# Start-up of the pipelined attention loop rewritten as straight-line code on all five engines, with the first query projection in its own PSUM bank

A Trainium2 kernel in raw Bass, reviewed for correctness before it was run.

## The reference

~~~python
import numpy as np
import jax
import jax.numpy as jnp
def _softmax(x, axis=-1):
    return jax.nn.softmax(x, axis=axis)
def _gelu(x):
    return jax.nn.gelu(x, approximate=True)
def _silu(x):
    return jax.nn.silu(x)
def _sigmoid(x):
    return jax.nn.sigmoid(x)
def _layernorm(x, axis=-1, eps=1e-05):
    m = jnp.mean(x, axis=axis, keepdims=True)
    v = jnp.var(x, axis=axis, keepdims=True)
    return (x - m) / jnp.sqrt(v + eps)
def _scatter_add(tgt, idx, src, axis=0):
    return tgt.at[idx].add(src)
def _segment_sum(src, seg, n):
    return jax.ops.segment_sum(src, seg, n)
kernel_name = 'mk_flamingo_gated_d1_seqx_r4_a8939d'
def setup_inputs(seed: int=0):
    np.random.seed(seed)
    _w = jnp.asarray
    def _rec_inputs():
        import jax
        import jax.numpy as jnp
        _rk = jax.random.key(seed)
        x = 7.22e-05 + 1 * jax.random.normal(jax.random.fold_in(_rk, 1), (16, 128, 256), jnp.float32)
        _lenS = 128 - jax.random.randint(jax.random.fold_in(_rk, 7), (16,), 0, max(1, 128 // 4) + 1, jnp.int32)
        _lenS2 = 128 - jax.random.randint(jax.random.fold_in(_rk, 8), (16,), 0, max(1, 128 // 4) + 1, jnp.int32)
        _ctx_768P = jax.random.normal(jax.random.fold_in(_rk, 11), (16, 16, 192), jnp.float32)
        _ctx_768c = jax.random.dirichlet(jax.random.fold_in(_rk, 511), 0.3 * jnp.ones((16,), jnp.float32), (16, 128))
        _ctx_768t = jnp.einsum('bsk,bkd->bsd', _ctx_768c, _ctx_768P)
        _ctx_768t = _ctx_768t * jax.lax.rsqrt(jnp.mean(jnp.square(_ctx_768t)) + 1e-12) * 0.953939
        ctx_768 = 2.09791e-05 + 1.00001 * (_ctx_768t + 0.3 * jax.random.normal(jax.random.fold_in(_rk, 611), (16, 128, 192), jnp.float32))
        _validS = jnp.arange(128)[None, :] < _lenS[:, None]
        _validS2 = jnp.arange(128)[None, :] < _lenS2[:, None]
        _causal = jnp.tril(jnp.ones((128, 128), dtype=bool))
        mask_BxS_bk0 = jnp.logical_not(jnp.broadcast_to(_validS[:, :], (16, 128)))
        _g = jax.random.normal(jax.random.fold_in(_rk, 9001), (2, 1), jnp.float32)
        _g = jnp.sign(_g) * jnp.maximum(jnp.abs(_g), 1.0) + (_g == 0) * 1.0
        g_xattn = _g[0]
        g_ffn = _g[1]
        return (x, ctx_768, mask_BxS_bk0, g_xattn, g_ffn)
    x, ctx_768, mask_BxS_bk0, g_xattn, g_ffn = _rec_inputs()
    def _L0_xattn_setup():
        import jax, jax.numpy as jnp
        import numpy as np
        NUM_HEADS = 16
        key = jax.random.key(seed)
        k1, k2, k3, k4, k5 = jax.random.split(key, 5)
        B, N, C = (4, 512, 256)
        N2, Cy = (256, 192)
        x = jax.random.normal(k1, (B, N, C), dtype=jnp.float32)
        y = jax.random.normal(k2, (B, N2, Cy), dtype=jnp.float32)
        pad_mask = jax.random.randint(k3, (B, N), 0, 2).astype(jnp.bool_)
        Wq = jax.random.normal(k4, (C, C), dtype=jnp.float32) * C ** (-0.5)
        Wkv = jax.random.normal(k5, (2 * C, Cy), dtype=jnp.float32) * Cy ** (-0.5)
        return {'x': x, 'y': y, 'pad_mask': pad_mask, 'Wq': Wq, 'Wkv': Wkv}
    _L0_xattn_all = _L0_xattn_setup()
    _L0_xattn_in = {k: v for k, v in _L0_xattn_all.items() if k in ('Wq', 'Wkv')}
    del _L0_xattn_all
    def _L0_ffn_setup():
        import jax, jax.numpy as jnp
        import numpy as np
        E = 8
        TOPK = 2
        H = 256
        I = 256
        ISH = I * 2
        B, S = (2, 256)
        key = jax.random.key(seed)
        ks = jax.random.split(key, 7)
        s = 0.02
        return {'hidden_states': jax.random.normal(ks[0], (B, S, H), jnp.float32), 'w_router': jax.random.normal(ks[1], (H, E), jnp.float32) * s, 'fc1_w': jax.random.normal(ks[2], (E, H, 2 * I), jnp.float32) * s, 'fc2_w': jax.random.normal(ks[3], (E, I, H), jnp.float32) * s, 'gate_w': jax.random.normal(ks[4], (H, ISH), jnp.float32) * s, 'up_w': jax.random.normal(ks[5], (H, ISH), jnp.float32) * s, 'down_w': jax.random.normal(ks[6], (ISH, H), jnp.float32) * s}
    _L0_ffn_all = _L0_ffn_setup()
    _L0_ffn_in = {k: v for k, v in _L0_ffn_all.items() if k in ('w_router', 'fc1_w', 'fc2_w', 'gate_w', 'up_w', 'down_w')}
    del _L0_ffn_all
    return {'x': x, 'ctx_768': ctx_768, 'mask_BxS_bk0': mask_BxS_bk0, 'g_xattn': g_xattn, 'g_ffn': g_ffn, 'L0_xattn_Wq': _L0_xattn_in['Wq'], 'L0_xattn_Wkv': _L0_xattn_in['Wkv'], 'L0_ffn_w_router': _L0_ffn_in['w_router'], 'L0_ffn_fc1_w': _L0_ffn_in['fc1_w'], 'L0_ffn_fc2_w': _L0_ffn_in['fc2_w'], 'L0_ffn_gate_w': _L0_ffn_in['gate_w'], 'L0_ffn_up_w': _L0_ffn_in['up_w'], 'L0_ffn_down_w': _L0_ffn_in['down_w']}
def reference(x, ctx_768, mask_BxS_bk0, g_xattn, g_ffn, L0_xattn_Wq, L0_xattn_Wkv, L0_ffn_w_router, L0_ffn_fc1_w, L0_ffn_fc2_w, L0_ffn_gate_w, L0_ffn_up_w, L0_ffn_down_w):
    import jax
    import jax.numpy as jnp
    def _L0_xattn_ref(x, y, pad_mask, Wq, Wkv):
        import jax, jax.numpy as jnp
        import numpy as np
        NUM_HEADS = 16
        B, N, C = x.shape
        N2 = y.shape[1]
        H = NUM_HEADS
        d = C // H
        scale = d ** (-0.5)
        q = (x @ Wq.T).reshape(B, N, H, d).transpose(0, 2, 1, 3)
        kv = (y @ Wkv.T).reshape(B, N2, 2, H, d).transpose(2, 0, 3, 1, 4)
        k, v = (kv[0], kv[1])
        attn = jnp.einsum('bhnd,bhmd->bhnm', q * scale, k)
        attn = jnp.where(pad_mask[:, None, :, None], attn, jnp.float32(-1000000000.0))
        attn = jax.nn.softmax(attn, axis=-1)
        out = jnp.einsum('bhnm,bhmd->bhnd', attn, v)
        return out.transpose(0, 2, 1, 3).reshape(B, N, C)
    def _L0_ffn_ref(hidden_states, w_router, fc1_w, fc2_w, gate_w, up_w, down_w):
        import jax, jax.numpy as jnp
        import numpy as np
        E = 8
        TOPK = 2
        H = 256
        I = 256
        ISH = I * 2
        B, S = (2, 256)
        orig_shape = hidden_states.shape
        x = hidden_states.reshape(-1, orig_shape[-1])
        logits = x @ w_router
        top_logits, top_idx = jax.lax.top_k(logits, TOPK)
        scores = jax.nn.softmax(top_logits, axis=-1)
        flat_idx = top_idx.reshape(-1)
        sorted_idx = jnp.argsort(flat_idx)
        permuted = x[sorted_idx // TOPK]
        eid = flat_idx[sorted_idx]
        out_perm = jnp.zeros((permuted.shape[0], orig_shape[-1]), x.dtype)
        for e in range(E):
            m = (eid == e).astype(x.dtype)[:, None]
            h1 = permuted * m @ fc1_w[e]
            proj, gate = jnp.split(h1, 2, axis=-1)
            out_perm = out_perm + jax.nn.silu(proj) * gate @ fc2_w[e]
        unperm = jnp.zeros_like(out_perm).at[sorted_idx].set(out_perm)
        moe_out = (unperm.reshape(-1, TOPK, orig_shape[-1]) * scores[:, :, None]).sum(axis=1)
        moe_out = moe_out.reshape(orig_shape)
        shared = jax.nn.silu(hidden_states @ gate_w) * (hidden_states @ up_w) @ down_w
        return moe_out + shared
    x = x + jnp.tanh(g_xattn[0]) * _L0_xattn_ref(_layernorm(x, axis=-1), ctx_768, mask_BxS_bk0, L0_xattn_Wq, L0_xattn_Wkv)
    x = x + jnp.tanh(g_ffn[0]) * _L0_ffn_ref(_layernorm(x, axis=-1), L0_ffn_w_router, L0_ffn_fc1_w, L0_ffn_fc2_w, L0_ffn_gate_w, L0_ffn_up_w, L0_ffn_down_w)
    return x
_drawn_inputs = setup_inputs
def setup_inputs(seed=0):
    import zlib
    import numpy as np
    out = dict(_drawn_inputs(seed))
    spreads = {}
    factors = {'L0_ffn_w_router': 6.186,
     'L0_ffn_fc1_w': 5.336,
     'L0_ffn_fc2_w': 5.33,
     'L0_ffn_gate_w': 2.735,
     'L0_ffn_up_w': 2.711,
     'L0_ffn_down_w': 2.695}
    for name, (base, spread) in spreads.items():
        noise = np.random.default_rng([zlib.crc32(name.encode()), seed]).standard_normal(out[name].shape)
        drawn = base * np.exp(spread * noise) if base else spread * noise
        out[name] = jnp.asarray(drawn.astype(out[name].dtype))
    for name, factor in factors.items():
        out[name] = (out[name] * factor).astype(out[name].dtype)
    return out
~~~

## The kernel before

This version passed the check below.

Parts that the change does not touch are left out, as marked.

~~~python
from contextlib import ExitStack
import numpy as np
import concourse.bass as bass
from concourse import mybir
ALU = mybir.AluOpType
ACT = mybir.ActivationFunctionType
F32 = mybir.dt.float32
F32R = mybir.dt.float32r
BF16 = mybir.dt.bfloat16
I32 = mybir.dt.int32
U32 = mybir.dt.uint32
U8 = mybir.dt.uint8
AX_X = mybir.AxisListType.X
P = 128
HEADS = 16
HD = 16
PIECES = 6
VW = 32
NV = 96
K_ROWS = [(0, 0), (0, 1), (0, 2), (1, 3), (1, 4), (2, 5)]
Q_ROWS = [(0, 0), (0, 3), (0, 5), (1, 1), (1, 4), (2, 2)]
TURN = 8
CLAMPED = "the tables are clamped to this range on the chip"
HEAD = 5
EPS = 1e-5
TWO_ONES = float(np.array([0x3F803F80], np.uint32).view(np.float32)[0])
# ... lines 27 to 36 left out
def build_program(nc, x, ctx_t, mask, gates, wq, wk, wv, w_router, fc1, fc2, gate_w, up_w, down_w, out):
    T, D = x.shape
    B = T // P
    G = B // 2
    TG = 2 * P
    KC = ctx_t.shape[0]
    E = w_router.shape[2]
    FI = fc1.shape[2] // 2
    ISH = gate_w.shape[2]
    R = T + P
    NULL_ROW = E * R
    NT = (2 * T + E * (P - 1)) // P
    ROW = D + 2
    CH = 4
    NCH = B // CH
    NJ = ISH // P
    xs = nc.dram_tensor("dispatched", (NULL_ROW + P, ROW), F32, kind="Internal").ap()
    ys = nc.dram_tensor("expert_rows", (2 * T, D), F32, kind="Internal").ap()
# ... lines 55 to 57 left out
    with ExitStack() as es:
        start = {}
        def sb(name, shape, dt=F32):
            start[name] = (nc.sbuf_base + 31) // 32 * 32
            return es.enter_context(nc.sbuf_tensor(name, shape, dt))
        def over(name, place, shape, words=0):
            return nc.alloc_sbuf_tensor_at(name, shape, F32R, offset=start[place] + 4 * words)
        def sem(name):
            return es.enter_context(nc.semaphore(name))
# ... lines 67 to 181 left out
        sil = pf[:, o0:o0 + 2 * FI].rearrange("p (r c) -> p r c", r=2)
        o0 += 2 * FI
        act = pf[:, o0:o0 + 2 * FI].rearrange("p (r c) -> p r c", r=2)
        o0 += 2 * FI
        act_hi, act_lo = over("act_hi", "probs", [P, 2, 2, P], o0), over("act_lo", "sig_0", [P, 2, 2, P], 4 * P)
        y_out = v_s[:, :, :, :].rearrange("p a b c -> p (a b c)")[:, 0:4 * D].rearrange("p (r c) -> p r c", r=4)
        dst_u = slot_u[:, 0, :]
        ps = es.enter_context(nc.psum_tensor("ps", [P, 8, 512], F32))
        ps_s = ps[:, 0:2, :].rearrange("p b (h t) -> p (b h) t", h=4)
        ps_t = ps[:, 2:4, :].rearrange("p b (h t) -> p (b h) t", h=4)
        ps_o = ps[:, 4, :]
        ps_kq = ps[:, 5, :]
        ps_v = ps[:, 6, :]
        ps_c = ps[:, 7, :]
        ps_x = ps_c.rearrange("p (k t) -> p k t", k=2)
        ps_m = ps_c[0:3 * HEADS, 256:256 + P // 2].bitcast(BF16)
        sums_0 = [ps[:, 5 + t // 2, D * (t % 2):D * (t % 2) + D] for t in range(CH)]
        sums = [ps[:, 4 + t, 0:D] for t in range(CH)]
        names = """x_in0 x_in1 x_rest ctx_in0 ctx_in1 wq_in wk_in wv_in kones_ok small_in wr_in ffn_in fc1_in fc2_in
            const_ok tanh_ok gates_done zero_row_ok v_ones_ok wr_ok
            ln1_var rs1_ok nm_ok xn_ok xnt_done xnt_ok k_done q_done v_done v_ok
            k1_ok k2_ok k3_ok q1_ok q2_ok q3_ok kr_ok qr_ok qst0 qst1 kst0 kst1
            s_done00 s_done01 s_done10 s_done11 max_ok00 max_ok01 max_ok10 max_ok11 pieces_ok0 pieces_ok1
            maxt_done0 maxt_done1 maxt_ok0 maxt_ok1 rows_in0 rows_in1
            st_done00 st_done01 st_done10 st_done11 probs_ok00 probs_ok01 probs_ok10 probs_ok11
# ... lines 207 to 214 left out
        S = {n: sem(n) for n in names}
# ... lines 216 to 255 left out
        STEPS = G + 6
        BANKS_0 = [(5, 6), (0, 1)]
        BANKS_1 = [(2, 3), (0, 1)]
        def live(g):
            return 0 <= g < G
        def expert_steps(eng, body, load=None):
            def run(i, c, n):
                values = load(i, c, n) if load else None
# ... lines 264 to 272 left out
        def _(sp):
            sp.dma_start(x_all[:, 0:2, :], x_view[:, 0:2, :]).then_inc(x_in0, 16)
            def load_ctx(g):
                if g >= 2:
                    sp.wait_ge(k_done, g - 1)
                    sp.wait_ge(v_done, g - 1)
                sp.dma_start(ctx_s[:, g % 2], ctx_t[:, :, TG * g:TG * g + TG]).then_inc(ctx_in[g % 2], 16)
            def stack_free(g):
                if g >= 2:
                    for j in range(2):
                        for h in range(2):
                            sp.wait_ge(st_done[j][h], g - 1)
            def stack_k(g, piece):
                sp.wait_ge(k_ok[piece], g + 1)
                for p, row in K_ROWS:
                    if p == piece:
                        sp.dma_start(k_st[row:PIECES * HD:PIECES, g % 2].rearrange("p h t -> p (h t)"),
                                     k_pc[:, p, :]).then_inc(kst[g % 2], 16)
            def stack_q(g, piece):
                sp.wait_ge(q_ok[piece], g + 1)
                for p, row in Q_ROWS:
                    if p == piece:
                        sp.dma_start(q_st[row:PIECES * HD:PIECES, g % 2].rearrange("p h t -> p (h t)"),
                                     q_pc[:, p, :]).then_inc(qst[g % 2], 16)
            def max_rows(g, j):
                sp.wait_ge(maxt_ok[j], g + 1)
                if g >= 2:
                    sp.wait_ge(st_done[j][0], g - 1)
                    sp.wait_ge(st_done[j][1], g - 1)
                sp.dma_start(q_st[PIECES * HD:PIECES * HD + 3, g % 2, :, P * j:P * j + P],
                             mx_t[:, j, :]).then_inc(rows_in[j], 16)
            for s in range(STEPS):
                if live(s - 3):
                    max_rows(s - 3, 0)
                if live(s - 2):
                    stack_q(s - 2, 0)
                    stack_q(s - 2, 1)
                    stack_q(s - 2, 2)
                if live(s - 3):
                    max_rows(s - 3, 1)
                if live(s):
                    load_ctx(s)
                if s == 0:
                    sp.dma_start(mask_u[:, :], mask).then_inc(small_in, 16)
                    sp.dma_start(gate_r[:, :], gates).then_inc(small_in, 16)
                    sp.dma_start(wv_s[:, :, :], wv).then_inc(wv_in, 16)
                    sp.dma_start(x_all[:, 2:4, :], x_view[:, 2:4, :]).then_inc(x_in1, 16)
                    sp.wait_ge(wr_ok, 1)
                    sp.dma_start(wr_s[:, :, 0:E], w_router).then_inc(wr_in, 16)
                    sp.dma_start(x_all[:, 4:B, :], x_view[:, 4:B, :]).then_inc(x_rest, 16)
                if live(s - 1):
                    stack_free(s - 1)
                    stack_k(s - 1, 0)
                    stack_k(s - 1, 1)
                    stack_k(s - 1, 2)
            sp.wait_ge(zero_row_ok, 1)
            sp.wait_ge(table_ok, 1)
            pads = nc.values_load_multi_w_load_instructions(
                pad_i[0:1, :], engines=[mybir.EngineType.SP], min_val=0, max_val=NULL_ROW - P)[1]
            for e in range(E):
                sp.dma_start(xs[bass.ds(pads[e], P), :], zrow[:, :]).then_inc(pad_out, 16)
            first = nc.values_load_multi_w_load_instructions(
# ... lines 335 to 339 left out
            def first_rows(i, c, n):
                at = base_i[0:1, c:c + n] if isinstance(i, int) else base_i[0:1, bass.ds(i * TURN + c, n)]
                return nc.values_load_multi_w_load_instructions(
                    at, engines=[mybir.EngineType.SP], min_val=0, max_val=NULL_ROW,
                    skip_runtime_bounds_check_because=CLAMPED)[1]
            def load_tile(t, row):
                r = t.c % 4
                if t.since(4):
                    sp.wait_ge(xst_done, t.n(-3))
                    sp.wait_ge(dst_ok, t.n(-3))
                sp.dma_start(xs_in[:, r, :], xs[bass.ds(row, P), :]).then_inc(tile_in[r], 16)
            expert_steps(sp, load_tile, lambda i, c, n: first if c == 0 else first_rows(i, c, n))
            for r in range(4):
                sp.wait_ge(ysc[r], 16 * len(range(r, NT, 4)))
            for c in range(NCH):
# ... lines 355 to 360 left out
                sp.dma_start(out_view[:, CH * (c - 2):CH * (c - 1), :],
                             x_all[:, CH * (c - 2):CH * (c - 1), :]).then_inc(out_done, 16)
            sp.wait_ge(y_added, NCH - 1)
            sp.dma_start(out_view[:, B - 2 * CH:B - CH, :], x_all[:, B - 2 * CH:B - CH, :]).then_inc(out_done, 16)
            for t in range(CH):
                sp.wait_ge(base_ok, B - CH + t + 1)
                sp.dma_start(out_view[:, B - CH + t, :], x_all[:, B - CH + t, :]).then_inc(out_done, 16)
            sp.wait_ge(out_done, 16 * (NCH - 1 + CH))
        @block.gpsimd
        def _(pool):
            nc.gpsimd.memset(wr_s[:, :, :], 0.0).then_inc(wr_ok, 1)
            nc.gpsimd.memset(ident[:, :], 0.0).then_inc(pool_link, 1)
            nc.gpsimd.memset(ident_b[:, :], 0.0).then_inc(pool_link, 1)
            nc.gpsimd.memset(before[:, :], 1.0).then_inc(pool_link, 1)
            nc.gpsimd.memset(tri_f[:, :, :], 1.0).then_inc(pool_link, 1)
            nc.gpsimd.memset(mhalf[:, :], -0.5).then_inc(pool_link, 1)
            pool.wait_ge(pool_link, 5)
            nc.gpsimd.affine_select(out=ident[:, :], in_=ident[:, :], compare_op=ALU.not_equal, fill=1.0,
                                    base=0, pattern=[[-1, P]], channel_multiplier=1).then_inc(const_ok, 1)
            nc.gpsimd.affine_select(out=ident_b[:, :], in_=ident_b[:, :], compare_op=ALU.not_equal, fill=1.0,
                                    base=0, pattern=[[-1, P]], channel_multiplier=1).then_inc(const_ok, 1)
            nc.gpsimd.affine_select(out=before[:, :], in_=before[:, :], compare_op=ALU.is_gt, fill=0.0,
                                    base=0, pattern=[[1, P]], channel_multiplier=-1).then_inc(const_ok, 1)
            nc.gpsimd.affine_select(out=tri_f[:, :, :], in_=tri_f[:, :, :], compare_op=ALU.is_ge, fill=0.0,
                                    base=0, pattern=[[1, 8], [-1, 8]], channel_multiplier=0).then_inc(const_ok, 1)
            nc.gpsimd.iota(e_i[:, :], pattern=[[1, 8]], base=0, channel_multiplier=0).then_inc(const_ok, 1)
            nc.gpsimd.iota(t_i[:, :], pattern=[[1, NT]], base=0, channel_multiplier=0).then_inc(const_ok, 1)
            nc.gpsimd.iota(dest_i[:, :], pattern=[[-2, 2], [-1, 2]], base=2 * T,
                           channel_multiplier=-2 * B).then_inc(const_ok, 1)
            nc.gpsimd.memset(zrow[:, :], 0.0).then_inc(zero_row_ok, 1)
            pool.wait_ge(zero_row_ok, 1)
            nc.gpsimd.dma_start(xs[NULL_ROW:NULL_ROW + P, :], zrow[:, :]).then_inc(scat[1], 16)
            def power1(b0, b1, count):
                pool.wait_ge(ln1_var, count)
                nc.gpsimd.tensor_tensor(rs1[:, b0:b1], ve1[:, b0:b1], mhalf[:, b0:b1], ALU.pow).then_inc(rs1_ok, 1)
            def power2(g, j):
                pool.wait_ge(ln2_var[j], g + 1)
                nc.gpsimd.tensor_tensor(rs2[:, g % 2, j:j + 1], ve2[:, g % 2, j:j + 1], mhalf[:, 0:1],
                                        ALU.pow).then_inc(rs2_ok[j], 1)
            def dispatch(g):
                pool.wait_ge(slots_ok, g + 1)
                pool.wait_ge(w_ok, g + 1)
                pool.wait_ge(dup_ok[0], g + 1)
                pool.wait_ge(dup_ok[1], g + 1)
                for m in range(4):
                    nc.gpsimd.indirect_dma_start(
                        xs, bass.IndirectOffsetOnAxis(slot_u[:, g % 2, m:m + 1], 0), row_s[:, g % 2, m, :], None,
                        bounds_check=NULL_ROW + P - 1, oob_is_err=False).then_inc(scat[g % 2], 16)
            def third(g, taken, rest, second, out, ready):
                pool.wait_ge(second, g + 1)
                if g:
                    pool.wait_ge(taken[(g - 1) % 2], 96 * ((g - 1) // 2 + 1))
                nc.gpsimd.tensor_tensor(out[:, 2, :], rest, out[:, 1, :], ALU.subtract).then_inc(ready, 1)
            power1(0, 2, 1)
            power1(2, 4, 2)
            for s in range(STEPS):
                if live(s - 3):
                    power2(s - 3, 0)
                if live(s - 5):
                    dispatch(s - 5)
                if live(s - 3):
                    power2(s - 3, 1)
                if live(s):
                    third(s, kst, k_rest, k_ok[1], k_pc, k_ok[2])
                if s == 0:
                    power1(4, B, 3)
                if live(s):
                    third(s, qst, q_rest, q_ok[1], q_pc, q_ok[2])
            def low_half(low, w, high):
                nc.gpsimd.tensor_tensor(low, w, high.bitcast(F32), ALU.subtract).then_inc(low_ok, 1)
            def scatter(t):
                r = t.c % 4
                tiles = held(pool, t.n(1))
                pool.wait_ge(pool_link, 5)
                pool.wait_ge(y_ok, tiles)
                pool.wait_ge(dst_ok, tiles)
                nc.gpsimd.indirect_dma_start(
                    ys, bass.IndirectOffsetOnAxis(dst_u[:, r:r + 1], 0), y_out[:, r, :], None,
                    bounds_check=2 * T - 1, oob_is_err=False).then_inc(ysc[r], 16)
                if isinstance(t.i, int) and t.c in (1, 3):
                    c = 2 + t.c // 2
                    tokens = slice(CH * P * c, CH * P * (c + 1))
                    pool.wait_ge(high_ok, c + 2)
                    low_half(xt_lo[:, :, tokens], xt_all[:, :, tokens], xt_hi[:, 2 * c - 4:2 * c - 2, :])
            for n, (low, w, high) in enumerate(((gate_lo, gate_s, gate_hi), (up_lo, up_s, up_hi),
                                                (down_lo, down_s, down_hi))):
                pool.wait_ge(gu_done, NJ)
                pool.wait_ge(flo_ok, E)
                if n == 2:
                    pool.wait_ge(down_done, 2 * CH)
                pool.wait_ge(high_ok, n + 1)
                low_half(low[:, :, :], w[:, :, :], high[:, :, :])
            expert_steps(pool, scatter)
        @block.scalar
        def _(sa):
            sa.dma_start(wk_s[:, :, :, :], wk).then_inc(wk_in, 16)
            sa.dma_start(wq_s[:, :, :, :], wq).then_inc(wq_in, 16)
            def load_experts(e):
                sa.dma_start(fc1_s[:, 2 * e:2 * e + 2, :], fc1[:, 2 * e:2 * e + 2, :]).then_inc(fc1_in, 16)
                sa.dma_start(fc2_s[:, 2 * e:2 * e + 2, :], fc2[:, 2 * e:2 * e + 2, :]).then_inc(fc2_in, 16)
            def norm1(g):
                sa.wait_ge(nm_ok, min(g + 1, 3))
                if g:
                    sa.wait_ge(xnt_done, g)
                for j in range(2):
                    b = 2 * g + j
                    nc.scalar.activation(xn[:, j, :], x_all[:, b, :], ACT.Identity, bias=nm1[:, b:b + 1],
                                         scale=rm1[:, b:b + 1]).then_inc(xn_ok, 1)
            def first(g, done, taken, out, ready):
                sa.wait_ge(done, g + 1)
                if g:
                    sa.wait_ge(taken[(g - 1) % 2], 96 * ((g - 1) // 2 + 1))
                nc.scalar.activation(out[:, 0, :], ps_kq, ACT.Copy).then_inc(ready, 1)
            def second(g, rest_ok, rest, out, ready):
                sa.wait_ge(rest_ok, g + 1)
                nc.scalar.activation(out[:, 1, :], rest, ACT.Copy).then_inc(ready, 1)
            def normed_t(g):
                sa.wait_ge(xnt_done, g + 1)
                if g:
                    sa.wait_ge(q_done, g)
                nc.scalar.activation(xn_t[:, :, :], ps_v.rearrange("p (k t) -> p k t", k=2),
                                     ACT.Copy).then_inc(xnt_ok, 1)
            def values_in(g):
                sa.wait_ge(v_done, g + 1)
                if g == 0:
# ... lines 486 to 493 left out
            def max_t(g, j):
                sa.wait_ge(maxt_done[j], g + 1)
                if g:
                    sa.wait_ge(rows_in[j], 16 * g)
                nc.scalar.activation(mx_t[:, j, :], ps_m, ACT.Copy).then_inc(maxt_ok[j], 1)
            def exp(g, j, h):
                sa.wait_ge(st_done[j][h], g + 1)
# ... lines 501 to 504 left out
            def heads_out(g, j):
# ... lines 506 to 508 left out
                elif g:
                    sa.wait_ge(ot_done[1], g)
                nc.scalar.activation(ot_s[:, :], ps_o, ACT.Copy).then_inc(ot_ok[j], 1)
            def second_row(g, j):
                sa.wait_ge(xn2_ok[j], g + 1)
                nc.scalar.activation(row_s[:, g % 2, 2 * j + 1, 0:D], row_s[:, g % 2, 2 * j, 0:D],
                                     ACT.Copy).then_inc(dup_ok[j], 1)
            def tokens_t(g):
                sa.wait_ge(x2t_done, g + 1)
                nc.scalar.activation(xt_all[:, :, TG * g:TG * g + TG], ps_x, ACT.Copy).then_inc(xt_ok, 1)
            def second_score(g):
                sa.wait_ge(dif_ok, g + 1)
                nc.scalar.activation(ex[:, :, :], dif[:, :, :], ACT.Exp).then_inc(ex_ok, 1)
            def high_of_fc1(e):
                sa.wait_ge(fc1_in, 16 * E)
                nc.scalar.activation(fc1_hi[:, 2 * e:2 * e + 2, :], fc1_s[:, 2 * e:2 * e + 2, :],
                                     ACT.Copy).then_inc(fhi_ok, 1)
            def gate_tanh(j):
                sa.wait_ge(gu0_done, j + 1)
                if j >= 2:
                    sa.wait_ge(hid0_ok, j - 1)
                nc.scalar.activation(sig_0[:, j % 2], ps[:, BANKS_0[j % 2][0], :], ACT.Tanh, scale=0.5
                                     ).then_inc(sig_ok, 1)
            sa.wait_ge(gates_done, 1)
            nc.scalar.activation(tg[:, :], ps_c[:, 0:2], ACT.Tanh).then_inc(tanh_ok, 1)
            for s in range(STEPS):
                if live(s - 4):
                    exp(s - 4, 1, 1)
                if live(s - 5):
                    tokens_t(s - 5)
                if live(s - 2):
                    first(s - 2, q_done, qst, q_pc, q_ok[0])
                if live(s - 3):
                    max_t(s - 3, 0)
                if live(s - 2):
                    values_in(s - 2)
                    second(s - 2, qr_ok, q_rest, q_pc, q_ok[1])
                if s == G + 4:
                    gate_tanh(2)
                if live(s - 5):
                    second_row(s - 5, 0)
                if live(s - 1):
                    normed_t(s - 1)
                if live(s - 4):
                    heads_out(s - 4, 1)
                if s == G + 3:
                    gate_tanh(0)
                if s >= G + 3:
                    high_of_fc1(2 * (s - G - 3))
                    high_of_fc1(2 * (s - G - 3) + 1)
                if live(s - 1):
                    first(s - 1, k_done, kst, k_pc, k_ok[0])
                if live(s - 3):
                    max_t(s - 3, 1)
# ... lines 563 to 587 left out
            def gate_silu(c, j, bank):
# ... lines 589 to 591 left out
                else:
                    sa.wait_ge(hid_ok, (c - 1) * NJ + j - 1)
                nc.scalar.activation(sil_sh[:, j % 2], ps[:, bank, :], ACT.Silu).then_inc(sil_ok, 1)
            def high_half(out, w):
                nc.scalar.activation(out, w, ACT.Copy).then_inc(high_ok, 1)
            gate_silu(1, 0, BANKS_1[0][0])
            gate_silu(1, 1, BANKS_1[1][0])
# ... lines 599 to 602 left out
            for e in range(E):
                nc.scalar.activation(fc2_hi[:, 2 * e:2 * e + 2, :], fc2_s[:, 2 * e:2 * e + 2, :],
                                     ACT.Copy).then_inc(f2hi_ok, 1)
            high_half(gate_hi[:, :, :], gate_s[:, :, :])
            gate_silu(1, 2, BANKS_1[0][0])
# ... lines 608 to 610 left out
            def rows_in_halves(t, d):
# ... lines 612 to 615 left out
                nc.scalar.activation(xs_hi[:, par],
                                     ps[:, par, 0:2 * P].rearrange("p (k t) -> p k t", k=2),
                                     ACT.Copy).then_inc(xst_ok, 1)
            def expert_silu(t, d):
                par = (t.c + d) % 2
                sa.wait_ge(h_done, t.n(d + 1))
                if t.since(2 - d):
                    sa.wait_ge(act_ok, t.n(d - 1))
                nc.scalar.activation(sil[:, par], ps[:, 2 + par, 0:FI], ACT.Silu).then_inc(silm_ok, 1)
            def expert_y(t, d):
                r = (t.c + d) % 4
# ... lines 627 to 656 left out
        def _(ve):
# ... lines 658 to 713 left out
            def attended(g, j):
# ... lines 715 to 717 left out
                nc.vector.tensor_tensor(atts[j].rearrange("p (h e) -> p h e", e=HD), o[:, :, 0:HD],
                                        rsum[:, :].unsqueeze(2).broadcast_to([P, HEADS, HD]),
                                        ALU.mult).then_inc(o_read[j], 1)
            def residual(g, j):
                ve.wait_ge(o_read[j], g + 1)
# ... lines 723 to 728 left out
            def norm2(g, j):
# ... lines 730 to 732 left out
                nc.vector.tensor_scalar(row_s[:, g % 2, 2 * j, 0:D], x_all[:, 2 * g + j, :], mv2[:, g % 2, j, 0:1],
                                        rs2[:, g % 2, j:j + 1], ALU.subtract, ALU.mult).then_inc(xn2_ok[j], 1)
            def logits(g):
                ve.wait_ge(router_done, g + 1)
                nc.vector.tensor_copy(lg[:, :, :], ps_c[:, 0:2 * NV].rearrange("p (j e) -> p j e", j=2)[:, :, 0:8]
                                      ).then_inc(lg_read, 1)
            def choice(g):
                ve.wait_ge(lg_read, g + 1)
                nc.vector.max(top[:, 0, :], lg[:, 0, :]).then_inc(dve_link, 1)
                links[0] += 1
                link(nc.vector.max(top[:, 1, :], lg[:, 1, :]))
                nc.vector.tensor_tensor(dif[:, :, :], top[:, :, 1:2], top[:, :, 0:1], ALU.subtract).then_inc(dif_ok, 1)
                nc.vector.max_index(topi[:, 0, :], top[:, 0, :], lg[:, 0, :]).then_inc(dve_link, 1)
                links[0] += 1
                link(nc.vector.max_index(topi[:, 1, :], top[:, 1, :], lg[:, 1, :]))
# ... lines 748 to 767 left out
            def weights(g):
# ... lines 769 to 775 left out
                nc.vector.tensor_tensor(rows[:, :, 1, D + 1:D + 2], rows[:, :, 0, D + 1:D + 2], ex[:, :, :],
                                        ALU.mult).then_inc(dve_link, 1)
                links[0] += 1
                link(nc.vector.tensor_copy(row_s[:, g % 2, :, D], dest_f[:, :]))
                nc.vector.tensor_scalar(dest_f[:, :], dest_f[:, :], -4.0, None, ALU.add).then_inc(w_ok, 1)
                ve.wait_ge(w_ok, g + 1)
            link(nc.vector.memset(v_s[:, :, :, :], 0.0))
            ones = v_s[:, :, :, :].rearrange("p a j (h e) -> p (a j h) e", e=VW)[:, :, HD:HD + 1]
            nc.vector.memset(ones, 1.0).then_inc(v_ones_ok, 1)
            ve.wait_ge(x_in0, 16)
            stats(0, 2)
            ve.wait_ge(small_in, 32)
            link(nc.vector.tensor_copy(mask_f[:, :], mask_u[:, :].bitcast(U8)))
            first_norm(0, 2, 1)
            ve.wait_ge(x_in1, 16)
            stats(2, 4)
            first_norm(2, 4, 2)
            for s in range(STEPS):
                if live(s - 2):
                    maxima(s - 2, 0, 0)
                if live(s - 5):
                    places(s - 5)
                if live(s - 4):
                    norm2(s - 4, 0)
                    norm2(s - 4, 1)
                if s == G + 3:
                    gated(1)
                if live(s - 2):
                    maxima(s - 2, 0, 1)
                if live(s - 3):
# ... lines 806 to 822 left out
                if live(s - 2):
                    pieces(s - 2, 1)
                if live(s - 4):
                    choice(s - 4)
                if s == G + 3:
                    gated(2)
                if live(s - 3):
                    attended(s - 3, 1)
                if live(s):
                    rest(s, ps_kq, k_ok[0], k_pc, k_ok[2], k_rest, kr_ok)
                if live(s - 3):
                    residual(s - 3, 1)
                if s == 0:
                    ve.wait_ge(x_rest, 16)
                    stats(4, B)
                    ve.wait_ge(const_ok, 9)
                    nc.vector.tensor_copy(e_f[:, :], e_i[:, :]).then_inc(dve_link, 1)
                    nc.vector.tensor_copy(t_f[:, :], t_i[:, :]).then_inc(dve_link, 1)
                    links[0] += 2
                    link(nc.vector.tensor_copy(dest_f[:, :], dest_i[:, :]))
                    link(nc.vector.tensor_scalar(er_f[:, :], e_f[:, :], float(R), None, ALU.mult))
                    nc.vector.memset(k_f[PIECES * HD:PIECES * HD + 3, :], TWO_ONES).then_inc(kones_ok, 1)
                    first_norm(4, B, 3)
                if s == G + 4:
                    gated(3)
                relink()
            def sum_and_add(c, at, banks):
                for t in range(CH):
                    ve.wait_ge(down_done, c * CH + t + 1 if c >= 1 else (t | 1) + 1)
                    xb = x_all[:, at + t, :] if isinstance(at, int) else x_all[:, bass.ds(at + t, 1), :].rearrange(
                        "p a d -> p (a d)")
                    nc.vector.scalar_tensor_tensor(xb, banks[t], tg[:, 1:2], xb, ALU.mult, ALU.add
                                                   ).then_inc(base_ok, 1)
            def times(c, j):
                ve.wait_ge(sil_ok, j + 1)
# ... lines 858 to 861 left out
            link(nc.vector.tensor_copy(c_f[:, :], ps_c[0:1, 224:232]))
            nc.vector.tensor_tensor(pad_f[:, :], er_f[0:1, :], c_f[:, :], ALU.add).then_inc(dve_link, 1)
            links[0] += 1
            link(nc.vector.tensor_scalar(c_up[:, :], c_f[:, :], float(P - 1), None, ALU.add))
# ... lines 866 to 871 left out
            nc.vector.tensor_scalar(jump[:, :], nt_f[:, :], float(-P), float(R), ALU.mult, ALU.add
                                    ).then_inc(dve_link, 1)
            links[0] += 1
            link(nc.vector.tensor_tensor(past[:, :, :], t_f[:, :].unsqueeze(2).broadcast_to([1, NT, 8]),
                                         end_f[:, :].unsqueeze(1).broadcast_to([1, NT, 8]), ALU.is_ge))
            nc.vector.tensor_tensor(past_j[:, :, :], past[:, :, :],
                                    jump[:, :].unsqueeze(1).broadcast_to([1, NT, 8]), ALU.mult
                                    ).then_inc(dve_link, 1)
            links[0] += 1
            link(nc.vector.reduce_sum(eid_f[:, :], past[:, :, :], AX_X))
            link(nc.vector.reduce_sum(base_f[:, :], past_j[:, :, :], AX_X))
            link(nc.vector.scalar_tensor_tensor(base_g[:, :], t_f[:, :], float(P), base_f[:, :], ALU.mult, ALU.add))
            link(nc.vector.tensor_scalar(eid_i[:, :], eid_f[:, :], float(E - 1), None, ALU.min))
            nc.vector.tensor_scalar(base_i[:, :], base_g[:, :], float(NULL_ROW), None, ALU.min).then_inc(table_ok, 1)
            def low_of_fc1(e):
                ve.wait_ge(fhi_ok, e + 1)
# ... lines 888 to 929 left out
            def expert_actt(t):
# ... lines 931 to 934 left out
                whole = ps[:, 4, 0:2 * P].rearrange("p (k t) -> p k t", k=2)
                nc.vector.tensor_copy(act_hi[:, par], whole).then_inc(ahi_ok, 1)
                ve.wait_ge(ahi_ok, t.n(1))
                nc.vector.tensor_tensor(act_lo[:, par], whole, act_hi[:, par].bitcast(F32),
# ... lines 939 to 985 left out
        def _(pe):
# ... lines 987 to 990 left out
                elif j == 1:
                    pe.wait_ge(hid0_ok, NJ)
                else:
                    pe.wait_ge(hid_ok, j - 1)
                for w, bank in zip((gate_s, up_s), BANKS_1[j % 2]):
                    for k in range(2):
                        last = nc.tensor.matmul(ps[:, bank, :], w[:, k, P * j:P * j + P],
                                                xt_all[:, k, CH * P:2 * CH * P], start=k == 0, stop=k == 1)
                last.then_inc(gu_done, 1)
            def keys(g):
                if g == 0:
                    pe.wait_ge(wk_in, 16)
                else:
                    pe.wait_ge(qr_ok, g)
                pe.wait_ge(ctx_in[g % 2], 16 * (g // 2 + 1))
                for c in range(2):
                    for k in range(2):
                        last = nc.tensor.matmul(ps_kq[:, TG * c:TG * c + TG], wk_s[:, k, c, :], ctx_s[:, g % 2, k, :],
                                                start=k == 0, stop=k == 1)
                last.then_inc(k_done, 1)
            def queries(g):
                if g == 0:
                    pe.wait_ge(wq_in, 16)
                pe.wait_ge(xnt_ok, g + 1)
                pe.wait_ge(kr_ok, g + 1)
                for c in range(2):
                    for k in range(2):
                        last = nc.tensor.matmul(ps_kq[:, TG * c:TG * c + TG], wq_s[:, k, c, :], xn_t[:, k, :],
                                                start=k == 0, stop=k == 1)
                last.then_inc(q_done, 1)
            def normed_t(g):
                if g:
                    pe.wait_ge(v_ok, g)
                pe.wait_ge(xn_ok, 2 * g + 2)
                for k in range(2):
                    for j in range(2):
                        at = TG * k + P * j
                        last = nc.tensor.matmul(ps_v[:, at:at + P], xn[:, j, P * k:P * k + P], ident[:, :],
                                                is_transpose=True, start=True, stop=True)
                last.then_inc(xnt_done, 1)
            def values_proj(g):
                if g == 0:
                    pe.wait_ge(wv_in, 16)
                pe.wait_ge(xnt_ok, g + 1)
                for j in range(2):
                    for k in range(2):
                        last = nc.tensor.matmul(ps_v[:, D * j:D * j + D], ctx_s[:, g % 2, k, P * j:P * j + P],
                                                wv_s[:, k, :], start=k == 0, stop=k == 1)
                last.then_inc(v_done, 1)
            def scores(g, j, h):
                if (j, h) == (0, 0):
                    pe.wait_ge(qst[g % 2], 96 * (g // 2 + 1))
                    pe.wait_ge(kst[g % 2], 96 * (g // 2 + 1))
                    if g:
                        pe.wait_ge(max_ok[1][1], g)
# ... lines 1046 to 1067 left out
            def scores_t(g, j, h):
                if h == 0:
# ... lines 1070 to 1074 left out
                    else:
                        pe.wait_ge(kones_ok, 1)
                else:
                    pe.wait_ge(probs_ok[j][0], g + 1)
# ... lines 1079 to 1115 left out
            def router(g):
                if g == 0:
                    pe.wait_ge(wr_in, 16)
                pe.wait_ge(xt_ok, g + 1)
                pe.wait_ge(maxt_ok[0], min(g + 3, G))
# ... lines 1121 to 1138 left out
            def gate_up_0(j):
                if j == 0:
                    pe.wait_ge(ffn_in, 48)
                    pe.wait_ge(xt_ok, 2)
                    pe.wait_ge(v_ok, G)
                    pe.wait_ge(qr_ok, G)
                elif j == 1:
                    pe.wait_ge(max_ok[1][1], G)
# ... lines 1147 to 1151 left out
                                                start=k == 0, stop=k == 1)
                last.then_inc(gu0_done, 1)
            def down_0():
                pe.wait_ge(hid0_ok, NJ)
                for t in range(CH):
                    for i in range(NJ):
                        last = nc.tensor.matmul(sums_0[t], hid_0[:, i, P * t:P * t + P], down_s[:, i, :],
                                                start=i == 0, stop=i == NJ - 1)
                    last.then_inc(down_done, 1)
            pe.wait_ge(small_in, 32)
            pe.wait_ge(const_ok, 9)
            nc.tensor.matmul(ps_c[:, 0:2], ones_r[:, :], gate_r[:, :], start=True, stop=True).then_inc(gates_done, 1)
            for s in range(STEPS - 1):
                if live(s - 1):
                    queries(s - 1)
                if live(s - 2):
                    scores(s - 2, 1, 0)
                    max_t(s - 2, 0)
                if live(s - 3):
                    values(s - 3, 1, 0)
                    values(s - 3, 1, 1)
                if s == G + 2:
                    gate_up_0(0)
                if live(s - 2):
                    scores(s - 2, 1, 1)
# ... lines 1177 to 1338 left out
def kernel(x, ctx_768, mask_BxS_bk0, g_xattn, g_ffn, L0_xattn_Wq, L0_xattn_Wkv, L0_ffn_w_router,
# ... lines 1340 to 1371 left out
    args = [nc.dram_tensor(n, a.shape, mybir.dt.from_np(a.dtype), kind="ExternalInput").ap()
            for n, a in arrays.items()]
    out = nc.dram_tensor("out", (batch * seq, d), F32, kind="ExternalOutput").ap()
# ... lines 1375 to 1378 left out
~~~

## The change

The first two steps of the software-pipelined loop are peeled off on every engine and written out in an order that suits the start, when few buffers are in use. The first group's queries go to the still idle bank 2 (`ps_q0`), so they need not wait for the keys to leave `ps_kq`, and the second group's keys can follow sooner. The first piece of those queries is stacked from the scalar queue, the ones rows of the keys are written by GpSimd instead of VectorE, and one-time VectorE work moves out of the loop. The loops then start at step 2 and run as before.

~~~diff
--- before.py
+++ after.py
@@ -190,8 +190,9 @@
         ps_s = ps[:, 0:2, :].rearrange("p b (h t) -> p (b h) t", h=4)
         ps_t = ps[:, 2:4, :].rearrange("p b (h t) -> p (b h) t", h=4)
         ps_o = ps[:, 4, :]
         ps_kq = ps[:, 5, :]
+        ps_q0 = ps[:, 2, :]
         ps_v = ps[:, 6, :]
         ps_c = ps[:, 7, :]
         ps_x = ps_c.rearrange("p (k t) -> p k t", k=2)
         ps_m = ps_c[0:3 * HEADS, 256:256 + P // 2].bitcast(BF16)
@@ -300,27 +301,33 @@
                     sp.wait_ge(st_done[j][0], g - 1)
                     sp.wait_ge(st_done[j][1], g - 1)
                 sp.dma_start(q_st[PIECES * HD:PIECES * HD + 3, g % 2, :, P * j:P * j + P],
                              mx_t[:, j, :]).then_inc(rows_in[j], 16)
-            for s in range(STEPS):
+            load_ctx(0)
+            sp.dma_start(mask_u[:, :], mask).then_inc(small_in, 16)
+            sp.dma_start(gate_r[:, :], gates).then_inc(small_in, 16)
+            sp.dma_start(wv_s[:, :, :], wv).then_inc(wv_in, 16)
+            sp.dma_start(x_all[:, 2:4, :], x_view[:, 2:4, :]).then_inc(x_in1, 16)
+            load_ctx(1)
+            sp.wait_ge(wr_ok, 1)
+            sp.dma_start(wr_s[:, :, 0:E], w_router).then_inc(wr_in, 16)
+            sp.dma_start(x_all[:, 4:B, :], x_view[:, 4:B, :]).then_inc(x_rest, 16)
+            stack_k(0, 0)
+            stack_k(0, 1)
+            stack_k(0, 2)
+            stack_q(0, 1)
+            stack_q(0, 2)
+            for s in range(2, STEPS):
                 if live(s - 3):
                     max_rows(s - 3, 0)
-                if live(s - 2):
+                if live(s - 2) and s > 2:
                     stack_q(s - 2, 0)
                     stack_q(s - 2, 1)
                     stack_q(s - 2, 2)
                 if live(s - 3):
                     max_rows(s - 3, 1)
                 if live(s):
                     load_ctx(s)
-                if s == 0:
-                    sp.dma_start(mask_u[:, :], mask).then_inc(small_in, 16)
-                    sp.dma_start(gate_r[:, :], gates).then_inc(small_in, 16)
-                    sp.dma_start(wv_s[:, :, :], wv).then_inc(wv_in, 16)
-                    sp.dma_start(x_all[:, 2:4, :], x_view[:, 2:4, :]).then_inc(x_in1, 16)
-                    sp.wait_ge(wr_ok, 1)
-                    sp.dma_start(wr_s[:, :, 0:E], w_router).then_inc(wr_in, 16)
-                    sp.dma_start(x_all[:, 4:B, :], x_view[:, 4:B, :]).then_inc(x_rest, 16)
                 if live(s - 1):
                     stack_free(s - 1)
                     stack_k(s - 1, 0)
                     stack_k(s - 1, 1)
@@ -412,20 +419,25 @@
                     pool.wait_ge(taken[(g - 1) % 2], 96 * ((g - 1) // 2 + 1))
                 nc.gpsimd.tensor_tensor(out[:, 2, :], rest, out[:, 1, :], ALU.subtract).then_inc(ready, 1)
             power1(0, 2, 1)
             power1(2, 4, 2)
-            for s in range(STEPS):
+            pool.wait_ge(rs1_ok, 2)
+            nc.gpsimd.memset(k_f[PIECES * HD:PIECES * HD + 3, :], TWO_ONES).then_inc(kones_ok, 1)
+            pool.wait_ge(kones_ok, 1)
+            third(0, kst, k_rest, k_ok[1], k_pc, k_ok[2])
+            third(0, qst, q_rest, q_ok[1], q_pc, q_ok[2])
+            power1(4, B, 3)
+            third(1, kst, k_rest, k_ok[1], k_pc, k_ok[2])
+            third(1, qst, q_rest, q_ok[1], q_pc, q_ok[2])
+            for s in range(2, STEPS):
                 if live(s - 3):
                     power2(s - 3, 0)
                 if live(s - 5):
                     dispatch(s - 5)
                 if live(s - 3):
                     power2(s - 3, 1)
                 if live(s):
                     third(s, kst, k_rest, k_ok[1], k_pc, k_ok[2])
-                if s == 0:
-                    power1(4, B, 3)
-                if live(s):
                     third(s, qst, q_rest, q_ok[1], q_pc, q_ok[2])
             def low_half(low, w, high):
                 nc.gpsimd.tensor_tensor(low, w, high.bitcast(F32), ALU.subtract).then_inc(low_ok, 1)
             def scatter(t):
@@ -465,13 +477,13 @@
                 for j in range(2):
                     b = 2 * g + j
                     nc.scalar.activation(xn[:, j, :], x_all[:, b, :], ACT.Identity, bias=nm1[:, b:b + 1],
                                          scale=rm1[:, b:b + 1]).then_inc(xn_ok, 1)
-            def first(g, done, taken, out, ready):
+            def first(g, done, taken, out, ready, whole=ps_kq):
                 sa.wait_ge(done, g + 1)
                 if g:
                     sa.wait_ge(taken[(g - 1) % 2], 96 * ((g - 1) // 2 + 1))
-                nc.scalar.activation(out[:, 0, :], ps_kq, ACT.Copy).then_inc(ready, 1)
+                nc.scalar.activation(out[:, 0, :], whole, ACT.Copy).then_inc(ready, 1)
             def second(g, rest_ok, rest, out, ready):
                 sa.wait_ge(rest_ok, g + 1)
                 nc.scalar.activation(out[:, 1, :], rest, ACT.Copy).then_inc(ready, 1)
             def normed_t(g):
@@ -530,25 +542,39 @@
                 nc.scalar.activation(sig_0[:, j % 2], ps[:, BANKS_0[j % 2][0], :], ACT.Tanh, scale=0.5
                                      ).then_inc(sig_ok, 1)
             sa.wait_ge(gates_done, 1)
             nc.scalar.activation(tg[:, :], ps_c[:, 0:2], ACT.Tanh).then_inc(tanh_ok, 1)
-            for s in range(STEPS):
+            norm1(0)
+            normed_t(0)
+            norm1(1)
+            first(0, k_done, kst, k_pc, k_ok[0])
+            second(0, kr_ok, k_rest, k_pc, k_ok[1])
+            first(0, q_done, qst, q_pc, q_ok[0], ps_q0)
+            sa.wait_ge(q_ok[0], 1)
+            for p, row in Q_ROWS:
+                if p == 0:
+                    sa.dma_start(q_st[row:PIECES * HD:PIECES, 0].rearrange("p h t -> p (h t)"),
+                                 q_pc[:, p, :]).then_inc(qst[0], 16)
+            second(0, qr_ok, q_rest, q_pc, q_ok[1])
+            values_in(0)
+            normed_t(1)
+            for s in range(2, STEPS):
                 if live(s - 4):
                     exp(s - 4, 1, 1)
                 if live(s - 5):
                     tokens_t(s - 5)
-                if live(s - 2):
+                if live(s - 2) and s > 2:
                     first(s - 2, q_done, qst, q_pc, q_ok[0])
                 if live(s - 3):
                     max_t(s - 3, 0)
-                if live(s - 2):
+                if live(s - 2) and s > 2:
                     values_in(s - 2)
                     second(s - 2, qr_ok, q_rest, q_pc, q_ok[1])
                 if s == G + 4:
                     gate_tanh(2)
                 if live(s - 5):
                     second_row(s - 5, 0)
-                if live(s - 1):
+                if live(s - 1) and s > 2:
                     normed_t(s - 1)
                 if live(s - 4):
                     heads_out(s - 4, 1)
                 if s == G + 3:
@@ -789,9 +815,22 @@
             first_norm(0, 2, 1)
             ve.wait_ge(x_in1, 16)
             stats(2, 4)
             first_norm(2, 4, 2)
-            for s in range(STEPS):
+            rest(0, ps_kq, k_ok[0], k_pc, k_ok[2], k_rest, kr_ok)
+            rest(0, ps_q0, q_ok[0], q_pc, q_ok[2], q_rest, qr_ok)
+            ve.wait_ge(x_rest, 16)
+            stats(4, B)
+            rest(1, ps_kq, k_ok[0], k_pc, k_ok[2], k_rest, kr_ok)
+            first_norm(4, B, 3)
+            ve.wait_ge(const_ok, 9)
+            nc.vector.tensor_copy(e_f[:, :], e_i[:, :]).then_inc(dve_link, 1)
+            nc.vector.tensor_copy(t_f[:, :], t_i[:, :]).then_inc(dve_link, 1)
+            links[0] += 2
+            link(nc.vector.tensor_copy(dest_f[:, :], dest_i[:, :]))
+            link(nc.vector.tensor_scalar(er_f[:, :], e_f[:, :], float(R), None, ALU.mult))
+            relink()
+            for s in range(2, STEPS):
                 if live(s - 2):
                     maxima(s - 2, 0, 0)
                 if live(s - 5):
                     places(s - 5)
@@ -831,19 +870,8 @@
                 if live(s):
                     rest(s, ps_kq, k_ok[0], k_pc, k_ok[2], k_rest, kr_ok)
                 if live(s - 3):
                     residual(s - 3, 1)
-                if s == 0:
-                    ve.wait_ge(x_rest, 16)
-                    stats(4, B)
-                    ve.wait_ge(const_ok, 9)
-                    nc.vector.tensor_copy(e_f[:, :], e_i[:, :]).then_inc(dve_link, 1)
-                    nc.vector.tensor_copy(t_f[:, :], t_i[:, :]).then_inc(dve_link, 1)
-                    links[0] += 2
-                    link(nc.vector.tensor_copy(dest_f[:, :], dest_i[:, :]))
-                    link(nc.vector.tensor_scalar(er_f[:, :], e_f[:, :], float(R), None, ALU.mult))
-                    nc.vector.memset(k_f[PIECES * HD:PIECES * HD + 3, :], TWO_ONES).then_inc(kones_ok, 1)
-                    first_norm(4, B, 3)
                 if s == G + 4:
                     gated(3)
                 relink()
             def sum_and_add(c, at, banks):
@@ -999,8 +1027,10 @@
                 last.then_inc(gu_done, 1)
             def keys(g):
                 if g == 0:
                     pe.wait_ge(wk_in, 16)
+                elif g == 1:
+                    pe.wait_ge(kr_ok, 1)
                 else:
                     pe.wait_ge(qr_ok, g)
                 pe.wait_ge(ctx_in[g % 2], 16 * (g // 2 + 1))
                 for c in range(2):
@@ -1008,15 +1038,17 @@
                         last = nc.tensor.matmul(ps_kq[:, TG * c:TG * c + TG], wk_s[:, k, c, :], ctx_s[:, g % 2, k, :],
                                                 start=k == 0, stop=k == 1)
                 last.then_inc(k_done, 1)
             def queries(g):
+                pe.wait_ge(xnt_ok, g + 1)
                 if g == 0:
                     pe.wait_ge(wq_in, 16)
-                pe.wait_ge(xnt_ok, g + 1)
-                pe.wait_ge(kr_ok, g + 1)
+                else:
+                    pe.wait_ge(kr_ok, g + 1)
+                whole = ps_kq if g else ps_q0
                 for c in range(2):
                     for k in range(2):
-                        last = nc.tensor.matmul(ps_kq[:, TG * c:TG * c + TG], wq_s[:, k, c, :], xn_t[:, k, :],
+                        last = nc.tensor.matmul(whole[:, TG * c:TG * c + TG], wq_s[:, k, c, :], xn_t[:, k, :],
                                                 start=k == 0, stop=k == 1)
                 last.then_inc(q_done, 1)
             def normed_t(g):
                 if g:
@@ -1160,9 +1192,18 @@
                     last.then_inc(down_done, 1)
             pe.wait_ge(small_in, 32)
             pe.wait_ge(const_ok, 9)
             nc.tensor.matmul(ps_c[:, 0:2], ones_r[:, :], gate_r[:, :], start=True, stop=True).then_inc(gates_done, 1)
-            for s in range(STEPS - 1):
+            normed_t(0)
+            keys(0)
+            queries(0)
+            keys(1)
+            values_proj(0)
+            normed_t(1)
+            values_proj(1)
+            scores(0, 0, 0)
+            scores(0, 0, 1)
+            for s in range(2, STEPS - 1):
                 if live(s - 1):
                     queries(s - 1)
                 if live(s - 2):
                     scores(s - 2, 1, 0)
~~~

## The check

The check is the build for the chip, then a run in the instruction-level simulator with its race detector on. The run must end, and the outputs must be finite and agree with the reference within bounds. The ways it can end:

A. it passes
B. a data race: two accesses to the same memory (SBUF, PSUM or DRAM) that nothing orders, a PSUM bank conflict among them
C. a semaphore race: a wait that different increments can meet, or an increment or clear that is not ordered with a wait and can change what the wait sees
D. deadlock or hang: instructions wait on each other for ever, whether the build finds the cycle, the simulator stops, or the run times out
E. NaN or inf turns up in an output or on the way
F. wrong values: finite, but they differ from the reference by more than the check allows
G. a read of memory that was never written or still holds another tile's data, or an access out of bounds
H. the build refuses the kernel: no space, an operand or instruction that the hardware rules do not allow, or a check of the builder such as low-precision accumulation
I. the chip stops the program with an error

## The review, before the run

**PSUM bank 2, the new user.**
- `queries(0)` writes `ps_q0` and raises `q_done`. ScalarE reads it in `first(0, q_done, ..., ps_q0)`, and VectorE reads it in `rest(0, ps_q0, q_ok[0], ...)`.
- The next writer of bank 2 is `scores_t` of group 0, through `ps_t`. PE reaches it only after `scores(0, 0, 0)`, which waits for `qst[0]` at 96.
- That count needs pieces 1 and 2. Piece 1 needs `qr_ok`, so both reads of bank 2 are finished by then.

**PSUM bank 5 (`ps_kq`).**
- `keys(1)` now waits `kr_ok` at 1 instead of `qr_ok`. `rest(0)` on the keys runs after `k_ok[0]`, so one wait covers both readers.
- No query of group 0 is in this bank any more. `queries(1)` waits `kr_ok` at 2, and `keys(2)` waits `qr_ok` at 2.

**PSUM bank 6 (`ps_v`).** The PE order is `normed_t(0)`, `values_proj(0)`, `normed_t(1)`, `values_proj(1)`. The waits are `xnt_ok` 1, `v_ok` 1 and `xnt_ok` 2, so each overwrite follows its reader.

**`qst[0]`, raised from two queues.**
- `Q_ROWS` has three rows of piece 0 (48 on the scalar queue), two of piece 1 and one of piece 2 (48 on SP). The sum is exactly 96.
- The scalar DMA is behind `sa.wait_ge(q_ok[0], 1)`.
- Every wait for 96 needs all six transfers. Group 2 can add to `qst[0]` only after group 1's `first` and `third` and group 0's `scores` have passed theirs.

**SBUF reuse.**
- `k_pc` and `q_pc` are rewritten by `first(1)` and `third(1)` behind 96 on `kst[0]` and `qst[0]`.
- `xn_t` is rewritten behind `q_done` 1, and `xn` behind `xnt_done` 1.
- `load_ctx(1)` fills an unused half. `load_ctx(2)` still waits `k_done` and `v_done` at 1.

**Ones rows.** The memset covers partitions 96 to 98, and the stacking DMAs end at row 95. It starts on a legal boundary, and PE's existing `kones_ok` wait orders the read. The pool's extra waits, `rs1_ok` 2 and `kones_ok` 1, are met by its own earlier instructions.

**Deadlock trace.**
- ScalarE: `norm1(0)`, `normed_t(0)` and `norm1(1)` need `nm_ok` at 2, which VectorE gives before its first `rest`. Then `first`/`second` for keys, `first` for queries, `second` for queries, `values_in(0)` and `normed_t(1)` follow.
- `values_in(0)` needs `values_proj(0)`, behind `keys(1)`, which needs only `kr_ok` 1 and `ctx_in[1]`.
- VectorE's `rest(1)` needs `k_ok[0]` at 2 from ScalarE's step 2. There `first(1)` precedes any possible `norm1(2)`, since the visible stretch from the loop's top through `max_t(s - 3, 1)` has no `norm1`. So placing `first_norm(4, B, 3)` after `rest(1)` closes no cycle.
- Pool does `power1(4, B, 3)` after `third(0)` for queries. That needs `q_ok[1]` 1, which does not depend on it. `stats(4, B)` comes before `rest(1)`.

**Coverage of the peeled steps.** The guards `s > 2` skip exactly `first(0)` for queries, `values_in(0)`, `second(0)`, `normed_t(1)` and SP's `stack_q(0)`, all written out above. The query `rest` inside the loop must be for group `s - 1`, because the old `keys(1)` needed it before `rest(1)` on the keys. So it resumes at group 1.

**Least trust.** The unshown bodies of the ScalarE and PE loops deserve the least. A weight load in the ScalarE loop conditioned on step 0 or 1 would vanish and leave `ffn_in` or `fc1_in` short. A `values_proj(s - 1)` in the PE loop would run group 1 twice. The explicit `values_proj(1)` suggests the loop has `values_proj(s)`, and the steps conditioned on `s == 0` on SP, Pool and VectorE were all moved, which argues for care.

**Numerics.** The arithmetic is the same. The bank changes for one group only, with the same start and stop flags.

Chances: A 81%, B 5%, C 2%, D 6%, E 1%, F 2%, G 1%, H 2%, I 0%.

Forecast: A

## The result

The version passed the check. It also gave the right result on a Trainium2 chip.

## An earlier try

An earlier version of this change failed with a data race:

~~~text
RaceCondition: Serialization hazard (Pool instruction with Q7 core 6 writing SBUF partitions 96-111 then Pool instruction with Q7 core 0 writing SBUF partitions 96-111): the earlier instruction is Pool instruction #22 and engine Pool is only synchronized with Pool instructions through #21 when the current instruction issues; two Q7 cores both reading, or both writing, the same 16 SBUF partitions at the same time can corrupt data and hang the Pool engine (seen on trn2 hardware). Make the Pool engine wait for the earlier instruction's completion before it issues the current one.
Earlier instruction:
I-646 :  PL TensorTensor wait:S[ln1_var]>=2 out=[dt.float32@rs1_set+2:[[16, 128], [1, 2]]] in=[dt.float32@ve1_set+2:[[16, 128], [1, 2]], dt.float32@mhalf_set+2:[[16, 128], [1, 2]]] op=AluOpType.pow  update:S[rs1_ok]++1
Current instruction:
I-647 :  PL Memset out=[dt.float32@stacks_set+790528:[[8192, 3], [1, 4096]]] mode=Const constant=1065369472  update:S[kones_ok]++1
~~~

From that version to this one:

~~~diff
--- before.py
+++ after.py
@@ -414,19 +414,21 @@
                         xs, bass.IndirectOffsetOnAxis(slot_u[:, g % 2, m:m + 1], 0), row_s[:, g % 2, m, :], None,
                         bounds_check=NULL_ROW + P - 1, oob_is_err=False).then_inc(scat[g % 2], 16)
             def third(g, taken, rest, second, out, ready):
                 pool.wait_ge(second, g + 1)
                 if g:
                     pool.wait_ge(taken[(g - 1) % 2], 96 * ((g - 1) // 2 + 1))
                 nc.gpsimd.tensor_tensor(out[:, 2, :], rest, out[:, 1, :], ALU.subtract).then_inc(ready, 1)
             power1(0, 2, 1)
             power1(2, 4, 2)
+            pool.wait_ge(rs1_ok, 2)
             nc.gpsimd.memset(k_f[PIECES * HD:PIECES * HD + 3, :], TWO_ONES).then_inc(kones_ok, 1)
+            pool.wait_ge(kones_ok, 1)
             third(0, kst, k_rest, k_ok[1], k_pc, k_ok[2])
             third(0, qst, q_rest, q_ok[1], q_pc, q_ok[2])
             power1(4, B, 3)
             third(1, kst, k_rest, k_ok[1], k_pc, k_ok[2])
             third(1, qst, q_rest, q_ok[1], q_pc, q_ok[2])
             for s in range(2, STEPS):
                 if live(s - 3):
                     power2(s - 3, 0)
                 if live(s - 5):
~~~

## Which parts matter

Each of these was run through the same check:

- the change without its part at lines 315 to 427 (from `if s == 0:`) of the kernel before: deadlocked ("DeadlockException: Deadlock detected! / simulate(): machine quiescent with 23 timeline(s) still parked — deadlock: /   core 0 I-1048: parked on SemWait { wait: SyncWait { sync_type: semaphore, id: 153, ant_name: Some("maxt_done1"), wait_mode: sem_ge_imm, wait_value: Some(1), wait_reg: None }, receive_overhead_ns: 8 }")
- the change without its part at lines 550 to 845 (from `if live(s - 1):`) of the kernel before: failed with a data race ("RaceCondition: Single-core race (core 0) / WRITE(stacks) without proper synchronization with prior op WRITE(stacks) which is Pool instruction #23, but this WRITE is only synchronized with Pool instructions through #22. / Prior Instruction I-648 :  PL Memset wait:S[rs1_ok]>=2 out=[dt.float32@stacks_set+790528:[[8192, 3], [1, 4096]]] mode=Const constant=1065369472  update:S[kones_ok]++1")

## Why

The version passed the simulator with its race detector on, and it gave the right result on a chip. The places below are ordered by risk.

**Pool and the ones rows.** In the new order, GpSimd writes partitions 96 to 98 of `k_f` right after `power1(2, 4, 2)`. The earlier try lacked the two waits around that memset and failed. The tool reported "engine Pool is only synchronized with Pool instructions through #21", while the earlier instruction was #22. That instruction waits `ln1_var` at 2, so it is `power1(2, 4, 2)`. By the tool's account its Q7 core 6 and the memset's Q7 core 0 both write partitions 96-111.

`pool.wait_ge(rs1_ok, 2)` cures this, because two `power1` calls have raised `rs1_ok` by then and 2 means both have finished. `pool.wait_ge(kones_ok, 1)` does the same for the memset before the next Pool write. `k_ok[1]`, which `third` waits for, comes from ScalarE and says nothing of the memset. A version with only the first wait was not run.

**One writer and one increment for the ones rows.** The memset had to leave VectorE and arrive on Pool together.
- With lines 550 to 845 left as before, VectorE keeps its own memset. The run failed on two unordered writes of `stacks`, the earlier one being Pool's memset. The message does not print the later one; VectorE's memset fits it.
- With lines 315 to 427 left as before, Pool has no memset of the ones rows while VectorE's is gone, so no printed line raises `kones_ok`. The run deadlocked.

In code order, the parked wait on `maxt_done1` fits ScalarE's `max_t(0, 1)` at step 3. PE's `pe.wait_ge(kones_ok, 1)` sits in `scores_t`, whose calls are left out. The reading that PE stops there and never reaches its own `max_t(0, 1)` is therefore inferred.

**Bank 2.** `queries(0)` writes `ps_q0`, and ScalarE and VectorE read it. The next writer is `scores_t`, which PE reaches only after `scores(0, 0, 0)`. That call waits for `qst[0]` at 96. Rows of piece 1 are sent only after `q_ok[1]`, and that needs `qr_ok`, so both reads are over.

**`qst[0]` from two queues.** Scalar adds 3 × 16 = 48 and SP adds (2 + 1) × 16 = 48. The waits for group 0 ask for 96, the whole sum of its transfers, so the order in which those six complete does not matter. `sa.wait_ge(q_ok[0], 1)` holds the scalar DMA until the activation has written its source. Dropping it would leave that pair unordered (not run).

**Bank 5.** `keys(1)` waits `kr_ok` at 1, which suffices only because group 0's queries are no longer in `ps_kq`. Had they stayed there, `keys(1)` could have overwritten them unread (not run).

**Guards.** `and s > 2` stops the loop from repeating the group-0 work and `normed_t(1)`. A repeat would add an extra count to `xnt_ok` and similar semaphores. The run without lines 550 to 845 also lacked the `normed_t` guard, but it stopped on the other race, so it shows nothing about the guard.

**Not settled.** The bodies of `rest` and most of the PE loop are left out. That they hold no cycle and no second run of a group rests on the pass. Each left-out part removed several edits at once.

## On a chip

The result states that this version also gave the right result on a Trainium2 chip, so the pass is confirmed there for what was run. The Pool cores running ahead of each other is an order that the simulator's race detector does check, as the earlier try shows. The Trainium skill's "GPSIMD Engine Reference" says consecutive Pool instructions are no barrier between cores, and the tool message says the hazard was seen on trn2 hardware.

## The review in hindsight

The forecast was right. The deciding steps were the count of `qst[0]` (48 + 48 = 96), the chain from `qr_ok` to bank 2's next writer, and the deadlock trace through `keys(1)` and `values_in(0)`.

There is one gap. The review says "The pool's extra waits, `rs1_ok` 2 and `kones_ok` 1, are met by its own earlier instructions." That is right, but it asks only whether the waits can hang, not what they are for. The earlier try shows that the memset fails without them, so this was the tightest place in the change.

The code pointed to it. `power1` writes `rs1` across all partitions, the memset covers three partitions starting at 96, and no other wait stands between the two. The same part of the review closed the ones rows with PE's `kones_ok` wait alone and did not look at Pool against Pool.

Naming the unshown loop bodies as least trusted was fair, since the printed lines could not close them.

## What to carry to other kernels

When an instruction moves to GpSimd, check it against the Pool instructions before and after it as if they ran on another engine, and also where they touch different tensors. The Q7 cores are not ordered by program order, and the tool message names two cores both reading, or both writing, the same 16 partitions as the hazard, so a wait on the earlier instruction's own semaphore may be needed even when no bytes are shared.
When a write and its semaphore increment move between engines, confirm that the old place is gone and the new one exists. Both left can be a race, and neither left can leave a wait that is never met.
When DMAs from two queues raise one semaphore, add up all the increments and wait for no less than the full sum, since an intermediate value does not tell which bytes have landed (the Trainium skill's "DMA: Bandwidth & Descriptors"). Check also that no later DMA can raise the same semaphore before the increments that this wait counts have landed.
